# A change to a kernel

A Trainium2 kernel in raw Bass. Each change is traced through the code before it is run; then its result is given, and at the end why.

## The inputs

From the reference program:

~~~python
kernel_name = 'mk_flamingo_gated_d4_seqx_r8_94ecb7'
~~~

The reference program's inputs, by name, type and shape:

~~~text
x: float32 [64, 128, 128]
ctx_512: float32 [64, 77, 64]
g_xattn: float32 [4]
g_ffn: float32 [4]
L0_xattn_Wq: float32 [128, 128]
L0_xattn_Wkv: float32 [256, 64]
L0_xattn_Wo: float32 [128, 128]
L0_ffn_Wg: float32 [4, 128]
L0_ffn_bg: float32 [4]
L0_ffn_Wi: float32 [512, 128]
L0_ffn_Wo: float32 [128, 512]
L0_ffn_A: float32 [4, 4, 128]
L0_ffn_B: float32 [4, 512, 4]
L1_xattn_Wq: float32 [128, 1024]
L1_xattn_Wk: float32 [64, 1024]
L1_xattn_Wv: float32 [64, 1024]
L1_xattn_Wo: float32 [1024, 128]
L1_xattn_bo: float32 [128]
L1_ffn_Wg: float32 [128, 8]
L1_ffn_W1: float32 [8, 128, 512]
L1_ffn_W3: float32 [8, 128, 512]
L1_ffn_W2: float32 [8, 512, 128]
L2_xattn_Wq: float32 [128, 128]
L2_xattn_bq: float32 [128]
L2_xattn_Wk: float32 [64, 128]
L2_xattn_bk: float32 [128]
L2_xattn_Wv: float32 [64, 128]
L2_xattn_bv: float32 [128]
L2_xattn_Wo: float32 [128, 128]
L2_xattn_bo: float32 [128]
L2_ffn_gate_w: float32 [16, 128]
L2_ffn_w_gate: float32 [16, 128, 64]
L2_ffn_w_up: float32 [16, 128, 64]
L2_ffn_w_down: float32 [16, 64, 128]
L2_ffn_ws_gate: float32 [128, 64]
L2_ffn_ws_up: float32 [128, 64]
L2_ffn_ws_down: float32 [64, 128]
L3_xattn_ln1_g: float32 [128]
L3_xattn_ln1_b: float32 [128]
L3_xattn_ln2_g: float32 [128]
L3_xattn_ln2_b: float32 [128]
L3_xattn_a1_wq: float32 [16, 128, 32]
L3_xattn_a1_wk: float32 [16, 128, 32]
L3_xattn_a1_wv: float32 [16, 128, 32]
L3_xattn_a1_li1_w: float32 [512, 128]
L3_xattn_a1_li1_b: float32 [128]
L3_xattn_a1_lnx_g: float32 [128]
L3_xattn_a1_lnx_b: float32 [128]
L3_xattn_a1_lny_g: float32 [128]
L3_xattn_a1_lny_b: float32 [128]
L3_xattn_a1_ln3_g: float32 [128]
L3_xattn_a1_ln3_b: float32 [128]
L3_xattn_a1_li2_w: float32 [128, 512]
L3_xattn_a1_li2_b: float32 [512]
L3_xattn_a1_li3_w: float32 [512, 128]
L3_xattn_a1_li3_b: float32 [128]
L3_xattn_a2_wq: float32 [16, 128, 32]
L3_xattn_a2_wk: float32 [16, 64, 32]
L3_xattn_a2_wv: float32 [16, 64, 32]
L3_xattn_a2_li1_w: float32 [512, 128]
L3_xattn_a2_li1_b: float32 [128]
L3_xattn_a2_lnx_g: float32 [128]
L3_xattn_a2_lnx_b: float32 [128]
L3_xattn_a2_lny_g: float32 [64]
L3_xattn_a2_lny_b: float32 [64]
L3_xattn_a2_ln3_g: float32 [128]
L3_xattn_a2_ln3_b: float32 [128]
L3_xattn_a2_li2_w: float32 [128, 512]
L3_xattn_a2_li2_b: float32 [512]
L3_xattn_a2_li3_w: float32 [512, 128]
L3_xattn_a2_li3_b: float32 [128]
L3_ffn_cn_w1: float32 [128, 128]
L3_ffn_cn_b1: float32 [128]
L3_ffn_cn_w2: float32 [128, 64]
L3_ffn_cn_b2: float32 [64]
L3_ffn_cn_w3: float32 [64, 32]
L3_ffn_cn_b3: float32 [32]
L3_ffn_cn_w4: float32 [32, 1]
L3_ffn_cn_b4: float32 [1]
L3_ffn_gc_w1: float32 [128, 64]
L3_ffn_gc_b1: float32 [64]
L3_ffn_gc_w2: float32 [64, 32]
L3_ffn_gc_b2: float32 [32]
L3_ffn_gc_w3: float32 [32, 1]
L3_ffn_gc_b3: float32 [1]
L3_ffn_adaptive_range: float32 [1]
~~~

## The kernel

This version passes the check below. Parts that the changes do not touch are left out, as marked.

~~~python
from contextlib import ExitStack
import numpy as np
import concourse.bass as bass
from concourse import mybir
F32 = mybir.dt.float32
F16 = mybir.dt.float16
BF16 = mybir.dt.bfloat16
U32 = mybir.dt.uint32
ALU = mybir.AluOpType
ACT = mybir.ActivationFunctionType
AX = mybir.AxisListType.X
P = 128
# ... lines 13 to 46 left out
        steps[name] = (steps[name][0], steps[name][1] + 1)
# ... lines 48 to 50 left out
def nth(it, per=1, c=None, ago=0, back=0):
    value = it.b * per + ((per - 1 if c is None else c) + 1 - back - ago * per)
    return None if isinstance(value, int) and value <= 0 else value
def loads(it, per=1):
    return (it.half + 1) * (16 * per)
class Stage:
# ... lines 57 to 60 left out
    def sb(self, name, shape, dtype=F32):
        return self.ctx.enter_context(self.nc.sbuf_tensor(f"{self.name}_{name}", list(shape), dtype))
    def sb2(self, name, shape, dtype=F32):
        return [self.sb(f"{name}{i}", shape, dtype) for i in range(2)]
    def ps(self, name):
        return self.ctx.enter_context(self.nc.psum_tensor(f"{self.name}_{name}", [P, BANK], F32))
    def ps2(self, name):
        return self.ctx.enter_context(self.nc.psum_tensor(f"{self.name}_{name}", [P, 2 * BANK], F32))
# ... lines 69 to 83 left out
class LnFront:
    def __init__(self, st, g, ps_xT):
        self.g, self.ps_xT = g, ps_xT
        self.stats, self.mv = st.sb2("stats", [P, 6]), st.sb2("mv", [P, 2])
# ... lines 88 to 92 left out
    def statistics(self, dve, it):
# ... lines 94 to 102 left out
        dve.bn_aggr(self.mv[p][:, :], self.stats[p][:, :]).then_inc(self.s_mv, 1)
    def inverse_deviation(self, pool, it):
# ... lines 105 to 114 left out
    def normalize(self, dve, it):
        p = it.par
        dve.wait_ge(self.s_mv, nth(it))
        dve.wait_ge(self.s_rstd, nth(it))
        if (due := nth(it, ago=2)) is not None:
            dve.wait_ge(self.s_turned, due)
        dve.tensor_scalar(self.xn[p][:, :], self.g.x[:, bass.ts(it.b, P)], self.mv[p][:, 0:1],
                          self.rstd[p][:, 0:1], ALU.subtract, ALU.mult).then_inc(self.s_xn, 1)
    def turn(self, pe, it):
        pe.wait_ge(self.s_xn, nth(it))
        if (due := nth(it, ago=1)) is not None:
            pe.wait_ge(self.s_xT, due)
        pe.transpose(self.ps_xT, self.xn[it.par][:, :], self.g.ident[:, :]).then_inc(self.s_turned, 1)
    def fetch(self, act, it, used, per=1):
# ... lines 129 to 132 left out
class Softmax:
# ... lines 134 to 172 left out
    def turn(self, pe, it, c, ready=None, ready_per=None):
# ... lines 174 to 210 left out
class GroupFront:
    def __init__(self, st, g, ps_xT, split=True):
        self.g, self.ps_xT, self.split = g, ps_xT, split
        self.stats, self.mv = st.sb("stats", [P, GROUP, 6]), st.sb2("mv", [P, GROUP, 2])
# ... lines 215 to 221 left out
    def statistics(self, dve, it):
# ... lines 223 to 233 left out
    def inverse_deviation(self, pool, it):
        p = it.par
        pool.wait_ge(self.s_mv, nth(it))
        if (due := nth(it, ago=2)) is not None:
            pool.wait_ge(self.s_rstd, due)
        pool.tensor_tensor(self.ve[p][:, :], self.mv[p][:, :, 1], self.g.eps[:, :], ALU.add).then_inc(self.s_ve, 1)
        pool.wait_ge(self.s_ve, nth(it))
        if (due := nth(it, ago=2)) is not None:
            pool.wait_ge(self.s_xn, due)
        pool.tensor_tensor(self.rstd[p][:, :], self.ve[p][:, :], self.g.minus_half[:, :], ALU.pow).then_inc(self.s_rstd, 1)
    def normalize(self, dve, it):
        p = it.par
        dve.wait_ge(self.s_rstd, nth(it))
        if (due := nth(it, ago=2)) is not None:
            dve.wait_ge(self.s_turned, due)
        for j in range(GROUP):
            last = dve.tensor_scalar(self.xn[p][:, j * P:(j + 1) * P], self.g.x[:, bass.ts(it.b * GROUP + j, P)],
                                     self.mv[p][:, j, 0:1], self.rstd[p][:, j:j + 1], ALU.subtract, ALU.mult)
        last.then_inc(self.s_xn, 1)
    def turn(self, pe, it):
        pe.wait_ge(self.s_xn, nth(it))
        if (due := nth(it, ago=1)) is not None:
            pe.wait_ge(self.s_xT, due)
        for j in range(GROUP):
            last = pe.transpose(self.ps_xT[:, j * P:(j + 1) * P], self.xn[it.par][:, j * P:(j + 1) * P], self.g.ident[:, :])
        last.then_inc(self.s_turned, 1)
    def fetch(self, act, it, used, per=1):
# ... lines 261 to 271 left out
class Router:
    def __init__(self, st, g, experts, front, ps, wg, bias=None):
        E = self.E = experts
        self.g, self.front, self.ps, self.wg, self.bias = g, front, ps, wg, bias
        self.logits, self.act_in = st.sb("logits", [P, GROUP, E]), st.sb("act_in", [P, GROUP, E])
        self.act_out, self.sel = st.sb("act_out", [P, GROUP, E]), st.sb("sel", [P, GROUP, E])
        self.same, self.above = st.sb("same", [P, GROUP, E, E]), st.sb("above", [P, GROUP, E, E])
        self.before = st.sb("before", [P, E, E])
        self.rank, self.one = st.sb("rank", [P, GROUP, E]), st.sb("one", [P, GROUP])
# ... lines 281 to 298 left out
    def fetch(self, dve, it):
# ... lines 300 to 304 left out
        if self.bias is None:
            last = dve.tensor_copy(self.logits[:, :, :], src)
        else:
            last = dve.tensor_tensor(self.logits[:, :, :], src,
                                     self.bias[:, :].unsqueeze(1).to_broadcast([P, GROUP, E]), ALU.add)
        last.then_inc(self.s_in, 1)
    def less_maximum(self, dve, it):
        dve.drain()
        dve.tensor_reduce(self.one[:, :], self.logits[:, :, :], AX, ALU.max)
        dve.drain()
        dve.tensor_tensor(self.act_in[:, :, :], self.logits[:, :, :], self.wide(self.one), ALU.subtract).then_inc(self.s_less, 1)
# ... lines 316 to 321 left out
    def reciprocal_of_sum(self, dve, v, eps=None, times=None):
        dve.tensor_reduce(self.one[:, :], v[:, :, :], AX, ALU.add)
        dve.drain()
        if eps is not None:
            dve.tensor_scalar(self.one[:, :], self.one[:, :], eps, None, ALU.add)
            dve.drain()
        dve.reciprocal(self.one[:, :], self.one[:, :])
        dve.drain()
        if times is not None:
            dve.tensor_scalar(self.one[:, :], self.one[:, :], times, None, ALU.mult)
# ... lines 332 to 358 left out
def make_attention_constants(pool, g, s_made):
    n = 0
    pool.memset(g.piece_mask[:, :, :], 1.0).then_inc(s_made, 1)
    pool.memset(g.minus_one[:, :, :], 0.0).then_inc(s_made, 1)
    n += 2
    pool.wait_ge(s_made, n)
    for c in range(10):
        lo = piece_heads(c)[0]
        m = g.piece_mask[:, c, :]
        pool.affine_select(out=m, in_=m, compare_op=ALU.is_ge, fill=0.0, base=c * P - KEYS * lo,
                           pattern=[[-KEYS, 3]], channel_multiplier=1).then_inc(s_made, 1)
    for k in range(8):
        part, j = k // 4, k % 4
        v = g.minus_one[:, j, :]
        for q in range(4):
            pool.affine_select(out=v, in_=v, compare_op=ALU.not_equal, fill=-1.0, base=-(32 * q + 4 * part + j),
                               pattern=[[0, KEYS]], channel_multiplier=1).then_inc(s_made, 1)
            n += 1
            pool.wait_ge(s_made, n + 10)
    n += 10
    for c in range(10):
        lo = piece_heads(c)[0]
        m = g.piece_mask[:, c, :]
        pool.affine_select(out=m, in_=m, compare_op=ALU.is_ge, fill=0.0, base=KEYS - 1 - c * P + KEYS * lo,
                           pattern=[[KEYS, 3]], channel_multiplier=-1).then_inc(s_made, 1)
# ... lines 384 to 386 left out
def small_head_attention(nc, g, name, wq, wk, wv, wo, bq=None, bk=None, bv=None, bo=None, gate=0):
# ... lines 388 to 391 left out
    biased = bq is not None
    n = g.B // GROUP
    UNITS = [range(0, 4), range(4, 8), range(8, 10)]
    first_use = name == "l0x"
    with Stage(nc, name) as st:
# ... lines 397 to 414 left out
        fr = GroupFront(st, g, pa, split=False)
# ... lines 416 to 420 left out
        s_q, s_qhi, s_qlo, s_k, s_khi, s_klo, s_keys = [st.sem(k) for k in ("s_q", "s_qhi", "s_qlo", "s_k", "s_khi", "s_klo", "s_keys")]
# ... lines 422 to 428 left out
        if biased:
# ... lines 430 to 436 left out
        def slots(steps, order):
            out = []
            for j in range(GROUP):
                for step, lag, ago in [steps[k] for k in order[j].split()]:
                    out.append((lambda it, f=step, j=(j - ago) % GROUP: f(it, j), lag + (1 if j < ago else 0)))
            return out
        with nc.Block() as block:
# ... lines 444 to 458 left out
            def _(pool):
                for i in range(2):
                    for p in range(2):
                        pool.memset(v_lo[p][i][:, :, :, D:E1], 0.0).then_inc(s_set, 1)
                    pool.memset(mh[i][:, :, :], 0.0).then_inc(s_set, 1)
                pool.memset(none[:, :, :], 0.0).then_inc(s_set, 1)
# ... lines 465 to 475 stand in the diff
                                       ALU.subtract).then_inc(s_ctx_lo, 1)
                    pool.wait_ge(s_ctx_lo, nth(it))
                def spread(it, j):
# ... lines 479 to 487 left out
                    last.then_inc(s_keys, 1)
                def value_rest(it, i):
                    pool.wait_ge(s_vhi, nth(it, 2, i))
                    if (due := nth(it, 12, 6 * i + 5, ago=2)) is not None:
                        pool.wait_ge(s_weigh, due)
                    pool.tensor_tensor(v_lo[it.par][i][:, :, :, 0:D], v_f[i][:, :, :, :], v_hi[it.par][i][:, :, :, 0:D],
                                       ALU.subtract).then_inc(s_vlo, 1)
                def split_max(it, j, h):
# ... lines 496 to 500 left out
                    high, low = mh[p][:, 2 * h:2 * h + 2, 0:4], mh[p][:, 2 * h:2 * h + 2, 4:8]
                    pool.tensor_tensor(high, m, none[:, :, :], ALU.add).then_inc(s_mh, 1)
                    pool.wait_ge(s_mh, nth(it, 8, 2 * j + h))
                    pool.tensor_tensor(low, m, high, ALU.subtract).then_inc(s_ml, 1)
                def add_bias(it):
                    x = g.x[:, bass.ts(it.b, GROUP * P)].rearrange("p (j d) -> p j d", d=P)
                    if first_of(it):
                        pool.wait_ge(s_bias, 2)
# ... lines 509 to 522 stand in the diff
                if biased:
                    pe.matmul(y_p, bqkv_s[:, 2:3].to_broadcast([P, P]), wo_s[:, :], start=True, stop=True).then_inc(s_bvo, 1)
                    pe.wait_ge(s_bias, 1)
                def turn_x(it):
                    if (due := nth(it, 2, ago=1)) is not None:
                        pe.wait_ge(s_vf, due)
                    fr.turn(pe, it)
                def queries(it):
                    pe.wait_ge(fr.s_xT, nth(it))
                    pe.matmul(pa[:, :], wq_s[:, :], fr.xT[it.par][:, :], start=True, stop=True).then_inc(s_q, 1)
                def keys_of(it):
                    pe.wait_ge(s_ctx[it.par], loads(it, 2))
                    pe.wait_ge(s_qlo, nth(it))
                    pe.matmul(pa[:, 0:GROUP * KEYS], wk_s[:, :], ctx2[it.par][0:CTX, :, :].rearrange("c b t -> c (b t)"),
                              start=True, stop=True).then_inc(s_k, 1)
                def values(it, i):
# ... lines 539 to 555 left out
                def score(it, j, h):
                    p = j % 2
                    pe.wait_ge(s_keys, nth(it, 4, j))
# ... lines 559 to 570 left out
                def shift(it, j, h):
                    if first_of(it) and j == 0 and h == 0:
                        pe.wait_ge(g.s_made, CONSTANTS)
# ... lines 574 to 580 left out
                def turn(it, j, u):
# ... lines 582 to 592 left out
                def weigh(it, j, u):
# ... lines 594 to 602 left out
                    for k, c in enumerate(UNITS[u]):
                        rows = P if c < 9 else PIECE_LAST
                        a, z = piece_heads(c)
                        cols = po[:, a * E1:(z + 1) * E1]
                        for m, (pp, vv) in enumerate(((p_hi, v_hi), (p_hi, v_lo), (p_lo, v_hi))):
# ... lines 608 to 614 stand in the diff
                def turn_o(it, j):
                    pe.wait_ge(s_o, nth(it, 4, j))
                    pe.transpose(oT_p, o_s[j % 2][:, :], g.ident[:, :]).then_inc(s_oTp, 1)
# ... lines 618 to 636 stand in the diff
                act.activation(wv_a[:, :], wv2[:, :], ACT.Copy, scale=SPLIT).then_inc(s_wv, 1)
                act.wait_ge(g.s_made, CONSTANTS)
                for v in v_hi[0] + v_hi[1]:
                    for k in range(2):
                        act.activation(v[:, 10 * k:10 * k + 10, :, D], g.piece_mask[:, :, :], ACT.Copy, scale=SPLIT).then_inc(s_ones, 1)
                def context_high(it):
                    p = it.par
                    act.wait_ge(s_ctx[p], loads(it, 2))
                    if (due := nth(it, 2, ago=2)) is not None:
                        act.wait_ge(s_v, due)
                    act.copy(ctxT[p][:, :, :, :], ctx2[p][:, :, :].unsqueeze(2).to_broadcast([P, GROUP, 3, KEYS])).then_inc(s_ctx_hi, 1)
                def fetch_x(it):
                    fr.fetch(act, it, s_q)
                def fetch_q(it):
# ... lines 651 to 654 left out
                    if biased:
                        act.activation(q_hi[p][:, :], pa[:, :], ACT.Identity, bias=bqkv_s[:, 0:1]).then_inc(s_qhi, 1)
                    else:
                        act.copy(q_hi[p][:, :], pa[:, :]).then_inc(s_qhi, 1)
                def fetch_k(it):
                    p = it.par
                    act.wait_ge(s_k, nth(it))
                    if (due := nth(it, 4, ago=2)) is not None:
                        act.wait_ge(s_keys, due)
                    dst, src = k_hi[p][:, :, :].rearrange("p b t -> p (b t)"), pa[:, 0:GROUP * KEYS]
                    if biased:
                        act.activation(dst, src, ACT.Identity, bias=bqkv_s[:, 1:2]).then_inc(s_khi, 1)
                    else:
                        act.copy(dst, src).then_inc(s_khi, 1)
                def fetch_v(it, i):
                    act.wait_ge(s_vf, nth(it, 2, i))
                    if (due := nth(it, 12, 6 * i + 5, ago=2)) is not None:
                        act.wait_ge(s_weigh, due)
                    act.copy(v_hi[it.par][i][:, :, :, 0:D], v_f[i][:, :, :, :]).then_inc(s_vhi, 1)
# ... lines 674 to 685 left out
                def high(it, j, u):
                    act.wait_ge(s_turn, nth(it, 12, 3 * j + u))
                    if (due := nth(it, 12, 3 * j + u, back=3)) is not None:
                        act.wait_ge(s_weigh, due)
                    act.activation(p_hi[u][:, :], turned[u % 2][:, 0:len(UNITS[u]) * P], ACT.Copy, scale=SPLIT_EXP).then_inc(s_hi, 1)
                def fetch_o(it, j):
                    act.wait_ge(s_oTp, nth(it, 4, j))
# ... lines 693 to 708 stand in the diff
                dve.wait_ge(s_w, all_weights)
                dve.wait_ge(s_wv, 1)
                dve.scalar_tensor_tensor(wv_b[0:CTX, :], wv2[0:CTX, :], SPLIT, wv_a[0:CTX, :], ALU.mult, ALU.subtract).then_inc(s_wv, 1)
                dve.memset(wv_b[CTX:P, :], 0.0).then_inc(s_wv, 1)
                if biased:
# ... lines 714 to 717 left out
                def statistics(it):
                    if isinstance(it.b, int) and it.b == 1 and first_use:
                        dve.wait_ge(g.s_x_rest, 16)
                    fr.statistics(dve, it)
                def query_rest(it):
                    p = it.par
                    dve.wait_ge(s_qhi, nth(it))
                    if biased:
# ... lines 726 to 728 left out
                def key_rest(it):
# ... lines 730 to 732 left out
                    if biased:
# ... lines 734 to 736 left out
                def block_values(it, i):
                    if first_of(it) and i == 0:
                        dve.wait_ge(g.s_made, CONSTANTS)
# ... lines 740 to 751 left out
                def rest(it, j, u):
                    dve.wait_ge(s_hi, nth(it, 12, 3 * j + u))
                    dve.scalar_tensor_tensor(p_lo[u][:, :], turned[u % 2][:, 0:len(UNITS[u]) * P], SPLIT_EXP, p_hi[u][:, :],
                                             ALU.mult, ALU.subtract).then_inc(s_lo, 1)
                def divide(it, j):
# ... lines 757 to 766 left out
                def add(it, j):
                    x = g.x[:, bass.ts(it.b * GROUP + j, P)]
                    if biased:
# ... lines 770 to 785 stand in the diff
    n = g.B // GROUP
    with Stage(nc, "l0f") as st:
        wg, bg, wi = st.sb("wg", [P, E]), st.sb("bg", [P, E]), st.sb("wi", [P, F])
# ... lines 789 to 797 left out
        fr = GroupFront(st, g, ps_xT)
# ... lines 799 to 804 left out
        with nc.Block() as block:
# ... lines 806 to 816 left out
            def _(pool):
                pool.memset(zeros[:, :], 0.0).then_inc(s_zeros, 1)
                rt.make_before(pool)
                skewed(pool, n, [(lambda it: fr.inverse_deviation(pool, it), 0)], 2)
            @block.tensor
            def _(pe):
# ... lines 823 to 834 left out
                def turn(it, j):
                    pe.wait_ge(s_hs, nth(it, GROUP, j))
                    if (due := nth(it, GROUP, j, back=1)) is not None:
                        pe.wait_ge(s_hT, due)
                    for t in range(FT):
                        last = pe.transpose(ps_hT[:, t * P:(t + 1) * P], hs[j % 2][:, t * P:(t + 1) * P], g.ident[:, :])
                    last.then_inc(s_hTp, 1)
# ... lines 842 to 849 left out
                steps = {**numbered("hidden", lambda it, c: hidden(it, c // E, c % E), GROUP * E, 2),
                         **numbered("turn", turn, GROUP, 2), **numbered("down", down, GROUP, 2),
                         "turn_x": (lambda it: fr.turn(pe, it), 1), "score": (lambda it: rt.score(pe, it), 1)}
                later(steps, "turn3 down2 down3")
                skewed(pe, n, in_order(steps, "hidden0 hidden1 hidden2 turn3 hidden3 down2 turn_x hidden4 hidden5 score turn0 "
                                              "hidden6 hidden7 down3 hidden8 hidden9 hidden10 turn1 hidden11 down0 hidden12 "
                                              "hidden13 hidden14 hidden15 turn2 down1"), 6)
            @block.scalar
            def _(act):
# ... lines 859 to 874 left out
                steps = {**numbered("relu", lambda it, c: relu_(it, c // E, c % E), GROUP * E, 2),
                         **numbered("fetch", fetch_hT, GROUP, 2), "fetch_x": (lambda it: fr.fetch(act, it, s_h, 4 * GROUP), 1),
                         "exp": (lambda it: rt.function(act, it, ACT.Exp), 1)}
                later(steps, "fetch3")
                skewed(act, n, in_order(steps, "relu0 relu1 relu2 relu3 fetch3 fetch_x relu4 relu5 relu6 relu7 fetch0 relu8 relu9 "
                                               "relu10 relu11 fetch1 exp relu12 relu13 relu14 relu15 fetch2"), 6)
            @block.vector
            def _(dve):
# ... lines 883 to 890 left out
                def scores(it):
                    dve.wait_ge(rt.s_out, nth(it))
                    rt.reciprocal_of_sum(dve, rt.act_out, times=SPLIT ** -2)
                    dve.tensor_tensor(rt.act_in[:, :, :], rt.act_out[:, :, :], rt.wide(rt.one), ALU.mult)
# ... lines 895 to 918 left out
                steps = {**numbered("pair", lambda it, c: pair(it, c // 2, c % 2), 2 * GROUP, 2), **numbered("total", total, GROUP, 2),
                         **numbered("add", add, GROUP, 2), "normalize": (lambda it: fr.normalize(dve, it), 1),
                         "statistics": (lambda it: fr.statistics(dve, it), 0), "remainder": (lambda it: fr.remainder(dve, it), 1),
# ... lines 922 to 924 left out
                steps = in_order(steps, "normalize pair0 pair1 total0 add2 statistics pair2 pair3 total1 remainder add3 logits "
# ... lines 926 to 931 left out
def l1_ffn(nc, g, a):
# ... lines 933 to 937 left out
    CHOICES = 2 * GROUP
    with Stage(nc, "l1f") as st:
# ... lines 940 to 942 left out
        slots, route = st.sb("slots", [P, n * CHOICES], U32), st.sb("weights", [P, n * CHOICES])
# ... lines 944 to 946 left out
        route_tokens(nc, g, a, st, n, E, F, TILES, wg, w13, w2, split, slots, route, table,
                     s_g, s_w13, s_w2, s_whi, s_wlo)
        run_experts(nc, g, st, E, F, TILES, w2, split, parts, down_w, table)
        combine(nc, g, st, n, slots, route)
def route_tokens(nc, g, a, outer, n, E, F, TILES, wg, w13, w2, split, slots, route, table, s_g, s_w13, s_w2, s_whi, s_wlo):
    tokens = g.B * P
    CHOICES = 2 * GROUP
    STEPS = tokens // TILE
    xs = g.xs
    with Stage(nc, "l1r") as st:
        ps_xT, ps_lg, ps_pos = st.ps("xT"), st.ps("lg"), st.ps("pos")
        fr = GroupFront(st, g, ps_xT, split=False)
# ... lines 959 to 964 left out
        pair, one = st.sb("pair", [P, GROUP, 2]), st.sb("pair_sum", [P, GROUP])
# ... lines 966 to 971 left out
        with nc.Block() as block:
# ... lines 973 to 984 left out
            def _(pool):
# ... lines 986 to 998 left out
                def send(it):
                    pool.wait_ge(fr.s_xn, nth(it))
                    pool.wait_ge(s_slot, nth(it))
                    for j in range(GROUP):
                        for c in range(2):
                            k = it.b * CHOICES + 2 * j + c
                            pool.indirect_dma_start(
                                xs[:, :], bass.IndirectOffsetOnAxis(ap=slots[:, k:k + 1], axis=0),
# ... lines 1007 to 1051 left out
            def _(dve):
# ... lines 1053 to 1057 left out
                def normalize(it):
                    if (due := nth(it, ago=2)) is not None:
                        dve.wait_ge(s_sent[it.par], (it.half) * (16 * CHOICES))
                    fr.normalize(dve, it)
# ... lines 1062 to 1103 left out
                def address(it):
# ... lines 1105 to 1114 left out
                    dve.tensor_copy(slots[:, bass.ts(it.b, CHOICES)], index[:, :]).then_inc(s_slot, 1)
# ... lines 1116 to 1151 left out
def run_experts(nc, g, outer, E, F, TILES, w2, split, parts, down_w, table):
# ... lines 1153 to 1155 left out
    with Stage(nc, "l1e") as st:
# ... lines 1157 to 1165 left out
        with nc.Block() as block:
# ... lines 1167 to 1193 left out
            def _(pe):
                def turn(it):
                    p = it.par
                    pe.wait_ge(s_x[p], loads(it))
                    if (due := nth(it, ago=1)) is not None:
                        pe.wait_ge(s_lo, due)
                    for k in range(W // P):
                        last = pe.transpose(ps_xT[:, k * P:(k + 1) * P], x_in[p][:, k * P:(k + 1) * P], g.ident[:, :])
                    last.then_inc(s_turned, 1)
# ... lines 1203 to 1230 left out
            def _(act):
                def high(it):
                    p = it.par
                    act.wait_ge(s_turned, nth(it))
                    if (due := nth(it, FT, ago=2)) is not None:
                        act.wait_ge(s_up, due)
                    act.activation(xhi[p][:, :], ps_xT[:, :], ACT.Copy, scale=SPLIT).then_inc(s_hi, 1)
# ... lines 1238 to 1267 left out
def combine(nc, g, outer, n, slots, route):
    CHOICES = 2 * GROUP
# ... lines 1270 to 1298 left out
def l2_ffn(nc, g, a):
# ... lines 1300 to 1304 left out
    with Stage(nc, "l2f") as st:
# ... lines 1306 to 1314 left out
        fr = GroupFront(st, g, ps_xT)
# ... lines 1316 to 1323 left out
        with nc.Block() as block:
# ... lines 1325 to 1346 left out
            def _(pe):
# ... lines 1348 to 1365 left out
                def turn(it, k):
# ... lines 1367 to 1400 left out
            def _(act):
                def fetch_x(it):
                    fr.fetch(act, it, s_up, K)
                    if first_of(it):
                        act.wait_ge(s_w, 16 * len(weights))
                        for (hi, lo), routed, shared in ((parts[0], gate_w, sg), (parts[1], up_w, su)):
                            act.activation(hi[:, 0:E * M], routed[:, :], ACT.Copy, scale=SPLIT).then_inc(s_whi, 1)
                            act.activation(hi[:, E * M:], shared[:, :], ACT.Copy, scale=SPLIT).then_inc(s_whi, 1)
# ... lines 1409 to 1431 left out
            def _(dve):
# ... lines 1433 to 1446 left out
                def weigh(it):
# ... lines 1448 to 1452 left out
                    dve.tensor_tensor(rt.w[it.par][:, :, :], rt.act_in[:, :, :], rt.wide(rt.one), ALU.mult).then_inc(rt.s_w, 1)
# ... lines 1454 to 1477 left out
def l1_xattn(nc, g, a):
# ... lines 1479 to 1483 left out
    with Stage(nc, "l1x") as st:
# ... lines 1485 to 1495 left out
        pa, po, py = st.ps("pa"), st.ps("po"), st.ps("py")
# ... lines 1497 to 1506 left out
        with nc.Block() as block:
            @block.sync
            def _(sp):
# ... lines 1510 to 1512 left out
                def context(it):
# ... lines 1514 to 1518 left out
                    one = g.ctxT_d[:, bass.ds(it.b, 1), :].rearrange("c b t -> c (b t)")
                    sp.dma_start(pair_ctx[p][0:CTX, 0:KEYS], one).then_inc(s_ctx[p], 16)
                    sp.dma_start(pair_ctx[p][CTX:P, KEYS:2 * KEYS], one).then_inc(s_ctx[p], 16)
# ... lines 1522 to 1524 left out
            def _(pool):
# ... lines 1526 to 1528 left out
                def add_bias(it):
                    x = g.x[:, bass.ts(it.b, P)]
                    pool.wait_ge(ln.s_xn, nth(it))
                    pool.tensor_tensor(x, x, bo[:, :], ALU.add).then_inc(s_bo, 1)
# ... lines 1533 to 1535 left out
            def _(pe):
# ... lines 1537 to 1550 left out
                def turn(it):
                    if (due := nth(it, 2, ago=1)) is not None:
                        pe.wait_ge(s_qT, due)
                    ln.turn(pe, it)
                def queries(it, c):
                    if c == 0:
                        pe.wait_ge(ln.s_xT, nth(it))
                    else:
                        pe.wait_ge(s_qT, nth(it, 2, 0))
                    for k in range(4):
                        last = pe.matmul(pa[:, k * P:(k + 1) * P], qk[:, (4 * c + k) * P:(4 * c + k + 1) * P],
                                         ln.xT[it.par][:, :], start=True, stop=True)
                    last.then_inc(s_q, 1)
# ... lines 1564 to 1579 left out
                def turn_o(it, c):
# ... lines 1581 to 1591 left out
                def output(it):
# ... lines 1593 to 1603 left out
            def _(act):
# ... lines 1605 to 1619 left out
                def fetch_o(it, c):
# ... lines 1621 to 1631 left out
            def _(dve):
                dve.wait_ge(s_w, 16 * len(weights))
                dve.tensor_scalar(bo[:, :], bo[:, :], g.gates[:, 1:2], None, ALU.mult).then_inc(s_gated_bo, 1)
                def divide(it, c):
# ... lines 1636 to 1664 left out
class Norm:
    def __init__(self, st, g, name, rows, width):
        self.g, self.rows, self.width = g, rows, width
        self.stats, self.mv = st.sb(f"{name}_st", [rows, 6]), st.sb2(f"{name}_mv", [rows, 2])
# ... lines 1669 to 1671 left out
    def statistics(self, dve, it, src):
        if (due := nth(it, ago=2)) is not None:
            dve.wait_ge(self.s_hat, due)
        if (due := nth(it, ago=2)) is not None:
            dve.wait_ge(self.s_ve, due)
        dve.sem_inc(self.s_pass, 1)
        dve.bn_stats(self.stats[:, :], src)
        dve.drain()
        dve.bn_aggr(self.mv[it.par][:, :], self.stats[:, :]).then_inc(self.s_mv, 1)
        dve.drain()
    def inverse_deviation(self, pool, it):
        p, r = it.par, self.rows
        pool.wait_ge(self.s_mv, nth(it))
        if (due := nth(it, ago=2)) is not None:
            pool.wait_ge(self.s_rstd, due)
        pool.tensor_tensor(self.ve[p][:, :], self.mv[p][:, 1:2], self.g.eps[0:r, 0:1], ALU.add).then_inc(self.s_ve, 1)
        pool.wait_ge(self.s_ve, nth(it))
        if (due := nth(it, ago=2)) is not None:
            pool.wait_ge(self.s_hat, due)
        pool.tensor_tensor(self.rstd[p][:, :], self.ve[p][:, :], self.g.minus_half[0:r, 0:1], ALU.pow).then_inc(self.s_rstd, 1)
# ... lines 1692 to 1695 left out
def l3_attention(nc, g, a, name, pre, first):
    D = 32
    G4 = P // D
    J = HEADS // G4
# ... lines 1700 to 1702 left out
    with Stage(nc, name) as st:
        wq, wk, wv = st.sb("wq", [P, HEADS * D]), st.sb("wk", [C, HEADS * D]), st.sb("wv", [C, HEADS * D])
        li1, bias, col = st.sb("li1", [P, J, P]), st.sb("bias", [P, P]), st.sb("col", [P, 4])
# ... lines 1706 to 1728 left out
        s_turn, s_xT, s_q, s_qT, s_k, s_kT, s_v, s_vals, s_keys = [
            st.sem(n) for n in ("s_turn", "s_xT", "s_q", "s_qT", "s_k", "s_kT", "s_v", "s_vals", "s_keys")]
# ... lines 1731 to 1741 left out
        with nc.Block() as block:
# ... lines 1743 to 1753 left out
            def _(pool):
# ... lines 1755 to 1760 left out
                def spread(it):
# ... lines 1762 to 1764 left out
                    pool.tensor_tensor(keys[it.par][:, :, :, :],
                                       kT[it.par][:, :, :].unsqueeze(2).to_broadcast([P, J, G4, T]),
                                       g.head32[:, :].unsqueeze(1).unsqueeze(3).to_broadcast([P, J, G4, T]),
                                       ALU.mult).then_inc(s_keys, 1)
                def begin_y(it):
                    if first_of(it):
                        pool.wait_ge(s_w, all_weights)
                    pool.tensor_tensor(g.y[:, bass.ts(it.b, P)], z(it), bias[:, :], ALU.add).then_inc(s_bias, 1)
# ... lines 1773 to 1786 left out
            def _(pe):
                def turn(it):
# ... lines 1789 to 1797 left out
                def queries(it):
                    if first_of(it):
                        pe.wait_ge(s_w, all_weights)
                    pe.wait_ge(s_xT, nth(it))
                    for j in range(J):
                        last = pe.matmul(pa[:, j * P:(j + 1) * P], wq[:, j * P:(j + 1) * P], xT[it.par][:, :], start=True, stop=True)
                    last.then_inc(s_q, 1)
                def keys_of(it):
                    pe.wait_ge(s_qT, nth(it))
                    for j in range(J):
                        last = pe.matmul(pa[:, j * T:(j + 1) * T], wk[:, j * P:(j + 1) * P], yT[it.par][:, :], start=True, stop=True)
                    last.then_inc(s_k, 1)
                def values(it):
                    pe.wait_ge(s_kT, nth(it))
                    pe.matmul(pa[0:T, :], yT[it.par][:, :], wv[:, :], start=True, stop=True).then_inc(s_v, 1)
                def score(it, c):
                    pe.wait_ge(s_keys, nth(it))
# ... lines 1815 to 1830 left out
                def turn_o(it):
# ... lines 1832 to 1835 left out
                def output(it):
# ... lines 1837 to 1851 left out
            def _(act):
                act.wait_ge(s_w, all_weights)
                def fetch_x(it):
# ... lines 1855 to 1862 left out
                    act.activation(yT[p][:, :], src, ACT.Identity, bias=col[0:C, 3:4], scale=col[0:C, 2:3]).then_inc(s_xT, 1)
# ... lines 1864 to 1868 left out
                def fetch_k(it):
                    act.wait_ge(s_k, nth(it))
                    if (due := nth(it, ago=2)) is not None:
                        act.wait_ge(s_keys, due)
                    act.copy(kT[it.par][:, :, :].rearrange("p j t -> p (j t)"), pa[:, 0:J * T]).then_inc(s_kT, 1)
                def fetch_v(it):
                    act.wait_ge(s_v, nth(it))
                    if (due := nth(it, 4, ago=2)) is not None:
                        act.wait_ge(sm.s_values, due)
                    if first:
                        act.copy(vals[it.par][:, :], pa[0:T, :]).then_inc(s_vals, 1)
                    else:
                        act.activation(vhi[it.par][:, :], pa[0:T, :], ACT.Copy, scale=SPLIT).then_inc(s_vhi, 1)
                def fetch_o(it):
# ... lines 1883 to 1896 left out
            def _(dve):
# ... lines 1898 to 1936 left out
                def divide(it):
# ... lines 1938 to 1948 left out
                def add(it):
                    y = g.y[:, bass.ts(it.b, P)]
                    if first:
                        dve.tensor_tensor(y, z(it), bias[:, :], ALU.add).then_inc(s_bias, 1)
# ... lines 1953 to 1968 left out
class GroupNorm:
    def __init__(self, st, g, name):
        self.g, self.stats, self.mv = g, st.sb(f"{name}_st", [P, GROUP, 6]), st.sb2(f"{name}_mv", [P, GROUP, 2])
# ... lines 1972 to 1974 left out
    def statistics(self, dve, it, src):
# ... lines 1976 to 1986 left out
    def inverse_deviation(self, pool, it):
        p = it.par
        pool.wait_ge(self.s_mv, nth(it))
        if (due := nth(it, ago=2)) is not None:
            pool.wait_ge(self.s_rstd, due)
        pool.tensor_tensor(self.ve[p][:, :], self.mv[p][:, :, 1], self.g.eps[:, :], ALU.add).then_inc(self.s_ve, 1)
        pool.wait_ge(self.s_ve, nth(it))
        if (due := nth(it, ago=2)) is not None:
            pool.wait_ge(self.s_hat, due)
        pool.tensor_tensor(self.rstd[p][:, :], self.ve[p][:, :], self.g.minus_half[:, :], ALU.pow).then_inc(self.s_rstd, 1)
# ... lines 1997 to 2002 left out
def l3_mlp(nc, g, a, name, pre, first):
# ... lines 2004 to 2007 left out
    with Stage(nc, name) as st:
# ... lines 2009 to 2031 left out
        with nc.Block() as block:
# ... lines 2033 to 2060 left out
            def _(pe):
                def turn(it):
                    pe.wait_ge(n3.s_hat, nth(it))
                    if (due := nth(it, ago=1)) is not None:
                        pe.wait_ge(s_yT, due)
                    for j in range(GROUP):
                        last = pe.transpose(ps_t[:, j * P:(j + 1) * P], yh[it.par][:, j * P:(j + 1) * P], g.ident[:, :])
                    last.then_inc(s_turn, 1)
# ... lines 2069 to 2075 left out
                def output(it, j):
# ... lines 2077 to 2087 left out
            def _(act):
                act.wait_ge(s_w, all_weights)
                def fetch(it):
# ... lines 2091 to 2093 left out
                    act.activation(yT[it.par][:, :], ps_t[:, :], ACT.Identity, bias=col[:, 1:2], scale=col[:, 0:1]).then_inc(s_yT, 1)
                def gelu(it, t):
# ... lines 2096 to 2098 left out
                    act.activation(hT[it.par][:, t, :], ps_h[t][:, :], ACT.Gelu, bias=b2[:, t:t + 1]).then_inc(s_hT, 1)
# ... lines 2100 to 2135 left out
def l3_ffn(nc, g, a):
# ... lines 2137 to 2141 left out
    with Stage(nc, "l3f") as st:
        w1, w2, w3, w4 = st.sb("w1", [P, P]), st.sb("w2", [P, H2]), st.sb("w3", [H2, H3]), st.sb("w4", [H3, 1])
        v1, v2, v3 = st.sb("v1", [P, H2]), st.sb("v2", [H2, H3]), st.sb("v3", [H3, 1])
# ... lines 2145 to 2159 left out
        fr = GroupFront(st, g, ps_xT, split=False)
# ... lines 2161 to 2176 left out
        with nc.Block() as block:
# ... lines 2178 to 2192 left out
            def _(pe):
# ... lines 2194 to 2201 left out
                def global1(it):
# ... lines 2203 to 2205 left out
                    pe.matmul(ps_g[0:H2, 0:GROUP], v1[:, :], mean[:, :], start=True, stop=True).then_inc(s_g1p, 1)
# ... lines 2207 to 2213 left out
                def turn(it, k):
                    pe.wait_ge(s_u[k - 1], nth(it))
                    if (due := nth(it, ago=1)) is not None:
                        pe.wait_ge(s_th[k], due)
                    for j in range(GROUP):
                        last = pe.transpose(ps_a[k][:, j * P:(j + 1) * P], u[k][it.par][:, j * P:(j + 1) * P], g.ident[:, :])
                    last.then_inc(s_uTp[k], 1)
# ... lines 2221 to 2243 left out
                steps = {"turn_x": (lambda it: fr.turn(pe, it), 1), "mean": (mean_token, 1), "global1": (global1, 1),
                         "global2": (global2, 1), "global3": (global3, 1)}
                for k in range(CYC):
                    for name, f in (("layer1", layer1), ("layer2", layer2), ("layer3", layer3), ("layer4", layer4)):
                        steps[f"{name}_{k}"] = (lambda it, k=k, f=f: f(it, k), LAG[k])
                    if k:
                        steps[f"turn{k}"] = (lambda it, k=k: turn(it, k), LAG[k])
                skewed(pe, n, in_order(steps, "turn1 layer1_0 turn2 layer1_2 layer1_1 mean turn_x layer2_0 layer2_2 layer2_1 "
                                              "layer3_0 layer3_2 global1 layer3_1 global2 layer4_0 layer4_2 layer4_1 global3"), 6)
            @block.scalar
            def _(act):
# ... lines 2255 to 2259 left out
                def gelu1(it, k):
# ... lines 2261 to 2263 left out
                    act.activation(h1[k][:, :], ps_b[k][:, :], ACT.Gelu, bias=b1[:, 0:1]).then_inc(s_h1[k], 1)
                def gelu2(it, k):
# ... lines 2266 to 2268 left out
                    act.activation(h2[k][:, :], ps_a[k][0:H2, :], ACT.Gelu, bias=b2[:, 0:1]).then_inc(s_h2[k], 1)
                def gelu3(it, k):
# ... lines 2271 to 2273 left out
                    act.activation(h3[k][:, :], ps_b[k][0:H3, :], ACT.Gelu, bias=b3[:, 0:1]).then_inc(s_h3[k], 1)
                def tanh(it, k):
# ... lines 2276 to 2278 left out
                    act.activation(th[k][:, :], ps_a[k][:, 0:GROUP], ACT.Tanh, bias=half[:, 0:1], scale=0.5).then_inc(s_th[k], 1)
# ... lines 2280 to 2285 left out
                def global1(it):
                    act.wait_ge(s_g1p, nth(it))
                    act.activation(gh1[:, :], ps_g[0:H2, 0:GROUP], ACT.Gelu, bias=c1[:, 0:1]).then_inc(s_g1, 1)
                def global2(it):
                    act.wait_ge(s_g2p, nth(it))
                    act.activation(gh2[:, :], ps_g[0:H3, 0:GROUP], ACT.Gelu, bias=c2[:, 0:1]).then_inc(s_g2, 1)
                def global3(it):
# ... lines 2293 to 2295 left out
                    act.activation(gth[:, :], ps_g[:, 0:GROUP], ACT.Tanh, bias=half[:, 1:2], scale=0.5).then_inc(s_gth, 1)
                steps = {"fetch_x": (lambda it: fr.fetch(act, it, s_h1p[0]), 1), "fetch_mean": (fetch_mean, 1),
# ... lines 2298 to 2303 left out
                skewed(act, n, in_order(steps, "fetch1 fetch2 gelu1_0 fetch_x gelu1_2 gelu1_1 gelu2_0 fetch_mean gelu2_2 gelu2_1 "
                                               "gelu3_0 global1 gelu3_2 global2 gelu3_1 tanh_0 tanh_1 global3 tanh_2"), 6)
            @block.vector
            def _(dve):
# ... lines 2308 to 2349 left out
                def normalize(it):
                    if (due := nth(it, ago=2)) is not None:
                        dve.wait_ge(s_u[0], due)
                    if (due := nth(it, ago=2)) is not None:
                        dve.wait_ge(s_meanp, due)
                    fr.normalize(dve, it)
                    if first_of(it):
                        constants()
                steps = {**{f"couple{k}": (lambda it, k=k: couple(it, k), LAG[k]) for k in range(CYC)}, "add": (add, LAG[2]),
                         "base": (coupling_base, 1), "normalize": (normalize, 1), "statistics": (lambda it: fr.statistics(dve, it), 0)}
                skewed(dve, n, in_order(steps, "normalize statistics couple0 couple1 couple2 base add"), 6)
class Globals:
    pass
def build(nc, a, out, stages):
# ... lines 2364 to 2366 left out
    with ExitStack() as ctx:
        def sb(name, shape):
            return ctx.enter_context(nc.sbuf_tensor(name, shape, F32))
# ... lines 2370 to 2374 left out
        g.s_made = ctx.enter_context(nc.semaphore("s_made"))
# ... lines 2376 to 2382 left out
        with Stage(nc, "init") as st:
            s_in, s_set, s_ident, s_gates, s_x = st.sem("s_in"), st.sem("s_set"), st.sem("s_ident"), st.sem("s_gates"), st.sem("s_x")
            with nc.Block() as block:
# ... lines 2386 to 2398 left out
                def _(pool):
# ... lines 2400 to 2413 left out
                        pool.affine_select(out=m[:, :], in_=m[:, :], compare_op=ALU.is_ge, fill=0.0,
                                           base=w - 1, pattern=[[w, k]], channel_multiplier=-1).then_inc(s_ident, 1)
                        n += 1
# ... lines 2417 to 2423 stand in the diff
    small_head_attention(nc, g, "l0x", a["L0_Wq"], a["L0_Wk"], a["L0_Wv"], a["L0_Wo"], gate=0)
def l2_xattn(nc, g, a):
    small_head_attention(nc, g, "l2x", a["L2_Wq"], a["L2_Wk"], a["L2_Wv"], a["L2_Wo"],
# ... lines 2427 to 2487 left out
~~~

## The check

Each version is built for the chip and then run in the instruction-level simulator with its race detector on. The run must end, and the outputs must be finite and agree with the reference within bounds. A version can fail by a data race, a semaphore race, a deadlock, NaN or inf, wrong values, a read of memory that it has not written, or a refusal by the build. The simulator fills memory that was never written with NaN and refuses most reads of bytes that still belong to an earlier tile. The race detector takes semaphore waits and drains, with what follows from them, as order. Queue order serves between TensorE's matmuls and transposes, except in the row-tile case below; on another engine it does not order a compute instruction's write after an earlier compute instruction's read, whatever the distance. It also counts as data races, when nothing orders them, two engines on one PSUM bank and 32-partition quadrant, reads included; two matmuls from different row tiles of one tiling mode into one bank and quadrant; and two Pool instructions in which different Q7 cores both read or both write the same 16 partitions, the cores being counted from each operand's start partition. A wait on an engine's compute instruction covers its earlier compute instructions. Most reads of SBUF or PSUM bytes last written under another tensor's name are refused, padding included.

## Change 1, to the kernel above

~~~diff
--- before.py
+++ after.py
@@ -465,11 +465,15 @@
                 pool.memset(blank[:, :], 0.0).then_inc(s_set, 1)
                 pool.wait_ge(s_set, 8)
                 pool.sem_inc(s_set, 1)
+                if first_use:
+                    make_attention_constants(pool, g, g.s_made)
                 def context_rest(it):
                     p = it.par
                     pool.wait_ge(s_ctx_hi, nth(it))
                     pool.wait_ge(fr.s_rstd, nth(it))
-                    if (due := nth(it, 8, 3, ago=1)) is not None:
+                    if (due := nth(it, 4, 0, ago=1)) is not None:
+                        pool.wait_ge(s_keys, due)
+                    if (due := nth(it, 8, 7, ago=2)) is not None:
                         pool.wait_ge(s_ml, due)
                     lo = ctxT[p][CTX:P, :, :, :]
                     pool.tensor_tensor(lo, ctx2[p][CTX:P, :, :].unsqueeze(2).to_broadcast([CTX, GROUP, 3, KEYS]), lo,
@@ -509,14 +513,14 @@
                     pool.wait_ge(fr.s_xn, nth(it))
                     pool.tensor_tensor(x, x, bvo_s[:, :].unsqueeze(1).to_broadcast([P, GROUP, P]), ALU.add).then_inc(s_bo, 1)
                 steps = {"maxA": (lambda it, j: split_max(it, j, 0), 2, 0), "maxB": (lambda it, j: split_max(it, j, 1), 2, 0)}
-                one = {"deviation": (lambda it, j: fr.inverse_deviation(pool, it), 0, 0), "rest": (lambda it, j: context_rest(it), 1, 0),
-                       "bias": (lambda it, j: add_bias(it), 1, 0), "value0": (lambda it, j: value_rest(it, 0), 1, 0),
+                one = {"deviation": (lambda it, j: fr.inverse_deviation(pool, it), 0, 0), "rest": (lambda it, j: context_rest(it), 0, 0),
+                       "bias": (lambda it, j: add_bias(it), 1, 0), "value0": (lambda it, j: value_rest(it, 0), 2, 0),
                        "value1": (lambda it, j: value_rest(it, 1), 2, 0), "next": (lambda it, j: spread(it, 0), 1, 0),
                        "s1": (lambda it, j: spread(it, 1), 2, 0), "s2": (lambda it, j: spread(it, 2), 2, 0),
                        "s3": (lambda it, j: spread(it, 3), 2, 0)}
                 steps.update(one)
-                skewed(pool, n, slots(steps, ["maxA value1 maxB s1", "maxA maxB rest s2 " + ("bias" if biased else ""),
-                                              "maxA maxB deviation s3", "maxA maxB next value0"]), 6)
+                skewed(pool, n, slots(steps, ["maxA s1 maxB value0", "maxA deviation s2 maxB value1",
+                                              "maxA s3 maxB " + ("bias" if biased else ""), "maxA next maxB rest"]), 6)
             @block.tensor
             def _(pe):
                 pe.wait_ge(s_w, all_weights)
@@ -608,7 +612,7 @@
                             v = vv[it.par][i][0:rows, 10 * (j % 2) + c, 0:z - a + 1, :].rearrange("p i e -> p (i e)")
                             last = pe.matmul(cols, pp[u][0:rows, at(k)], v, start=(c == 0 and m == 0), stop=(c == 9 and m == 2),
                                              skip_group_check=True)
-                        if c < 9:
+                        if u < 2:
                             pe.matmul(po[:, HEADS * E1:BANK], blank[:, 0:P], blank[:, HEADS * E1:BANK], start=False, stop=False,
                                       skip_group_check=True)
                     last.then_inc(s_weigh, 1)
@@ -618,19 +622,19 @@
                 def output(it, j):
                     pe.wait_ge(s_oT, nth(it, 4, j))
                     pe.matmul(y_p, oT[j % 2][:, :], wo_s[:, :], start=True, stop=True).then_inc(s_y, 1)
-                steps = {"x": (lambda it, j: turn_x(it), 1, 0), "q": (lambda it, j: queries(it), 1, 0), "k": (lambda it, j: keys_of(it), 1, 0),
-                         "v0": (lambda it, j: values(it, 0), 1, 0), "v1": (lambda it, j: values(it, 1), 2, 0),
-                         "turn_o": (turn_o, 2, 2), "output": (output, 2, 2)}
+                steps = {"x": (lambda it, j: turn_x(it), 0, 0), "q": (lambda it, j: queries(it), 1, 0), "k": (lambda it, j: keys_of(it), 1, 0),
+                         "v0": (lambda it, j: values(it, 0), 1, 0), "v1": (lambda it, j: values(it, 1), 1, 0),
+                         "turn_o": (turn_o, 2, 1), "output": (output, 2, 1)}
                 for h, half_name in enumerate("AB"):
                     steps["score" + half_name] = (lambda it, j, h=h: score(it, j, h), 2, 0)
                     steps["mt" + half_name] = (lambda it, j, h=h: turn_max(it, j, h), 2, 0)
                     steps["shift" + half_name] = (lambda it, j, h=h: shift(it, j, h), 2, 0)
                 for u in range(3):
-                    steps[f"turn{u}"] = (lambda it, j, u=u: turn(it, j, u), 2, 1)
+                    steps[f"turn{u}"] = (lambda it, j, u=u: turn(it, j, u), 2, 1 if u else 0)
                     steps[f"weigh{u}"] = (lambda it, j, u=u: weigh(it, j, u), 2, 1)
-                fronts = ["v1 x", "q", "k", "v0"]
-                skewed(pe, n, slots(steps, ["scoreA turn0 turn_o scoreB output " + f + " mtA turn1 weigh0 shiftA mtB turn2 shiftB weigh1 weigh2"
-                                            for f in fronts]), 6)
+                fronts = [("", "q"), ("", "k"), ("", "v0"), ("v1", "x")]
+                skewed(pe, n, slots(steps, ["scoreA turn1 turn2 weigh0 mtA weigh1 shiftA weigh2 scoreB turn0 " + mid +
+                                            " turn_o mtB output shiftB " + end for mid, end in fronts]), 6)
             @block.scalar
             def _(act):
                 act.wait_ge(s_w, all_weights)
@@ -693,16 +697,16 @@
                     if (due := nth(it, 4, j, back=2)) is not None:
                         act.wait_ge(s_y, due)
                     act.copy(oT[j % 2][:, :], oT_p).then_inc(s_oT, 1)
-                steps = {"c": (lambda it, j: context_high(it), 1, 0), "x": (lambda it, j: fetch_x(it), 1, 0),
+                steps = {"c": (lambda it, j: context_high(it), 0, 0), "x": (lambda it, j: fetch_x(it), 1, 0),
                          "q": (lambda it, j: fetch_q(it), 1, 0), "k": (lambda it, j: fetch_k(it), 1, 0),
-                         "v0": (lambda it, j: fetch_v(it, 0), 1, 0), "v1": (lambda it, j: fetch_v(it, 1), 2, 0), "o": (fetch_o, 2, 2)}
+                         "v0": (lambda it, j: fetch_v(it, 0), 2, 0), "v1": (lambda it, j: fetch_v(it, 1), 2, 0), "o": (fetch_o, 2, 1)}
                 for h, half_name in enumerate("AB"):
                     steps["m" + half_name] = (lambda it, j, h=h: fetch_max(it, j, h), 2, 0)
                     steps["exp" + half_name] = (lambda it, j, h=h: exponential(it, j, h), 2, 0)
                 for u in range(3):
-                    steps[f"high{u}"] = (lambda it, j, u=u: high(it, j, u), 2, 1)
-                fronts = ["v1 x", "c q", "k", "v0"]
-                skewed(act, n, slots(steps, ["o high0 " + f + " mA high1 expA mB high2 expB" for f in fronts]), 6)
+                    steps[f"high{u}"] = (lambda it, j, u=u: high(it, j, u), 2, 1 if u else 0)
+                fronts = [("x", "v0"), ("q", "v1"), ("k", ""), ("", "c")]
+                skewed(act, n, slots(steps, [begin + " high1 high2 mA expA " + mid + " high0 o mB expB" for begin, mid in fronts]), 6)
             @block.vector
             def _(dve):
                 dve.tensor_reduce(four[:, :], g.head8[:, :].rearrange("p (a b) -> p b a", b=4), AX, ALU.max).then_inc(s_four, 1)
@@ -770,16 +774,17 @@
                         dve.wait_ge(s_bo, nth(it))
                     dve.wait_ge(s_y, nth(it, 4, j))
                     dve.scalar_tensor_tensor(x, y_p, g.gates[:, gate:gate + 1], x, ALU.mult, ALU.add).then_inc(s_x, 1)
-                steps = {"stats": (lambda it, j: statistics(it), 0, 0), "norm": (lambda it, j: fr.normalize(dve, it), 1, 0),
+                steps = {"stats": (lambda it, j: statistics(it), 0, 0), "norm": (lambda it, j: fr.normalize(dve, it), 0, 0),
                          "q": (lambda it, j: query_rest(it), 1, 0), "k": (lambda it, j: key_rest(it), 1, 0),
-                         "v0": (lambda it, j: block_values(it, 0), 1, 0), "v1": (lambda it, j: block_values(it, 1), 2, 0),
-                         "divide": (divide, 2, 2), "add": (add, 2, 2)}
+                         "v0": (lambda it, j: block_values(it, 0), 1, 0), "v1": (lambda it, j: block_values(it, 1), 1, 0),
+                         "divide": (divide, 2, 1), "add": (add, 2, 1)}
                 for h, half_name in enumerate("AB"):
                     steps["max" + half_name] = (lambda it, j, h=h: maximum(it, j, h), 2, 0)
                 for u in range(3):
-                    steps[f"rest{u}"] = (lambda it, j, u=u: rest(it, j, u), 2, 1)
-                fronts = ["norm v1", "q", "k stats", "v0"]
-                skewed(dve, n, slots(steps, ["divide maxA rest0 maxB add " + f + " rest1 rest2" for f in fronts]), 6)
+                    steps[f"rest{u}"] = (lambda it, j, u=u: rest(it, j, u), 2, 1 if u else 0)
+                fronts = [("", "", "stats"), ("q", "", "norm"), ("k", "", ""), ("v0", "v1", "")]
+                skewed(dve, n, slots(steps, ["maxA rest1 rest2 " + begin + " maxB divide rest0 " + mid + " add " + end
+                                             for begin, mid, end in fronts]), 6)
 def l0_ffn(nc, g, a):
     E, R, F = 4, 4, 512
     FT = F // P
@@ -2417,7 +2422,6 @@
                     pool.wait_ge(s_ident, n)
                     pool.tensor_copy(g.ident16[:, :], g.ident[:, :]).then_inc(s_ident, 1)
                     pool.wait_ge(s_ident, n + 1)
-                    make_attention_constants(pool, g, g.s_made)
         for s in stages:
             s(nc, g, a)
 def l0_xattn(nc, g, a):
~~~

### Trace

1. Hunks in order.
   - Pool setup: `make_attention_constants` now runs in the l0x Pool stream when `first_use`. It touches `g.piece_mask`, `g.minus_one`, `g.s_made`.
   - `context_rest`: the self-wait `s_ml` (8,3,ago 1) becomes `s_keys` (4,0,ago 1) plus `s_ml` (8,7,ago 2).
   - Pool order: `rest` lag 1→0, `value0` 1→2, slots reordered.
   - `weigh`: the blank matmul is guarded by `u < 2`, not `c < 9` (bank `po`).
   - PE: `x` lag 0, `v1` lag 1, `turn_o`/`output` one slot old, `turn0` in its own slot, new order.
   - ACT: `c` lag 0, `v0` lag 2, `o` one slot old, `high0` own slot.
   - DVE: `norm` lag 0, `v1` lag 1, `divide`/`add` one slot old, `rest0` own slot.
   - Init: the old call is removed.

2. Constants. Does a reader see unmade bytes? ACT has `act.wait_ge(g.s_made, CONSTANTS)` before reading `piece_mask`. PE `shift` waits at its first trip, and DVE `block_values` waits at `first_of(it) and i == 0`. The Pool routine waits only on its own `s_made` increments, so it needs no other engine. The Pool memsets ahead of it number 4+2+1+1 = 8, matching `wait_ge(s_set, 8)`. The l2x stage skips the call and uses the finished tensors. Closed by those three waits.

3. Pool core overlap. `lo = ctxT[p][CTX:P, ...]` starts at a later partition, so its cores differ from those of full-height Pool work; earlier Pool work must be waited for.
   - Tick 0: `deviation(0)`, then `rest(0)`. `wait_ge(fr.s_rstd, 1)` covers the deviation and all setup before it, including the last affine_selects.
   - Tick 1: slot 2 may run `bias(0)`, slot 3 runs `next` = spread(0,0), then `rest(1)`. The `s_keys` due value is 4+1-4 = 1, exactly spread(0,0), which covers earlier work. The `s_ml` value is 16-8-8 = 0, so None, and no split has run.
   - Tick 2: slot 3 is maxA(0,3), spread(1,0), maxB(0,3), rest(2). `s_ml` due is 16+8-16 = 8, the last split of trip 0.
   - Tick 10: `s_ml` due is 72 = 8*9, the splits of trips 0 to 8, the last one just issued.
   - Drain ticks have no `rest`.
   After it, `pool.wait_ge(s_ctx_lo, nth(it))` fences the next Pool instruction. Every tick is fenced on both sides.

4. Is `ctxT[p]` overwritten early? `context_high(t)` runs in tick t slot 3 and waits `s_v` for 2(t-2)+2 increments. Values(t-2) is issued on PE in tick t-1. The low half follows through `s_ctx_hi`. Values(t-1) come in tick t slots 2 and 3, after rest(t-1) in tick t-1. No read precedes its write, and no cycle appears.

5. Front through `pa`. PE issues x(t) at the end of tick t, then q, k, v0 at the ends of slots 0, 1, 2 of tick t+1 and v1 mid slot 3.
   - DVE stats(t) slot 0, Pool deviation(t) slot 1, DVE norm(t) end of slot 1: `s_rstd` arrives.
   - x(t) waits `s_vf` for 2t, the block of v1(t-1), mid slot 3 on DVE and ahead of that slot's `add`.
   - q: ACT slot 1 begin, DVE slot 1 begin; PE `keys_of` waits `s_qlo` at slot 1 end.
   - k: ACT and DVE slot 2 begin; DVE v0 is slot 3 begin.
   The chain is acyclic. The x data at b=1 is still guarded, since stats(1) waits `s_x_rest` ahead of norm(1).

6. Values. DVE writes `v_f` for trip t-1 in tick t slot 3. ACT v0/v1 and Pool value0/value1 take it in tick t+1 slots 0 and 1. Weigh of token group j=0 falls in slot 1 and j=2 (i=1) in slot 3, so the operands are issued first. The next `block_values` comes in slot 3 of that tick, after both readers. Its waits lie in omitted lines 740 to 751; the order suits them without a cycle. `v_hi` and `v_lo` are guarded by `s_weigh` two trips back.

7. Token pipeline, slot j. PE: scoreA, turn1/turn2(j-1), weigh0, mtA, weigh1, shiftA, weigh2, scoreB, turn0(j), turn_o(j-1), mtB, output, shiftB.
   - ACT high1, high2 precede mA; DVE rest1, rest2 precede maxB. Weigh1 and weigh2 therefore get `s_lo`.
   - turn0(j) reuses `turned[0]` after turn2(j-1); rest2(j-1) is already earlier on DVE.
   - The count 3j+u keeps its order: turn0(j), turn1(j), turn2(j), turn0(j+1).
   - high0(j) waits `s_weigh` back 3, weigh0(j-1), earlier in the same PE slot.
   - divide(j-1) sits after maxB and before rest0; turn_o needs it, then ACT `o`, then output, then DVE `add`. No cycle.

8. Can turn0(j) hang on exponentials? It precedes mtB and shiftB of the same j, so it may wait only for half A. expA depends on shiftA, already issued. Unit 0 is pieces 0 to 3, 512 columns. Ten pieces with the last partial hold more than 9*128 = 1152 columns, so half A exceeds 576, enough if the halves are equal. Whether the wait in lines 582 to 592 counts only half A is not printed. A full-j wait would deadlock; the printed lines do not show one.

9. Blank matmul. For units 0 and 1 all c are below 9, so both guards agree. For unit 2, c=8 loses its blank and c=9 never had one. `blank` is zero and its columns start at `HEADS * E1`, beyond the head sums. The head groups still open with `start=(c == 0 and m == 0)`, which clears the bank's bits, and all heads' columns follow in PE order. Nothing summed is lost.

10. PSUM sharing by `oT_p` and `y_p`: their banks are in omitted lines. If they share `po`, turn_o follows divide through `s_o`, and output follows ACT's read through `s_oT`. Weigh(j) still comes one slot after add(j-1), the same distance as before (formerly weigh(j) slot j+1, add(j-1) slot j+1, with output ahead of it). A wait on the preceding add stays satisfiable. The guard itself is not printed.

11. Weighing. No printed line gives a certain fault. The open risks are the half-A wait of turn0, then bank sharing. The riskiest new access is the offset-partition `context_rest` beside other Pool work, closed by the `s_keys` and `s_ml` waits whose values fit at ticks 0, 1, 2 and 10. The forecast is a pass, with the omitted waits as the remaining doubt.

Verdict before the run: it passes the check (chance of passing: 71 in 100).

### Result

The version passed the check. It also gave the right result on a Trainium2 chip.

## Why change 1 passed

A near version failed with a data race:

~~~text
RaceCondition: Serialization hazard (Pool instruction with Q7 core 4 reading SBUF partitions 64-79 then Pool instruction with Q7 core 0 reading SBUF partitions 64-79): the earlier instruction is Pool instruction #86 and engine Pool is only synchronized with Pool instructions through #84 when the current instruction issues; two Q7 cores both reading, or both writing, the same 16 SBUF partitions at the same time can corrupt data and hang the Pool engine (seen on trn2 hardware). Make the Pool engine wait for the earlier instruction's completion before it issues the current one.
Earlier instruction:
[cut]
~~~

From that version to this one:

~~~diff
--- before.py
+++ after.py
@@ -472,4 +472,6 @@
                     pool.wait_ge(s_ctx_hi, nth(it))
                     pool.wait_ge(fr.s_rstd, nth(it))
+                    if (due := nth(it, 4, 0, ago=1)) is not None:
+                        pool.wait_ge(s_keys, due)
                     if (due := nth(it, 8, 7, ago=2)) is not None:
                         pool.wait_ge(s_ml, due)
~~~

The place most easily broken is `context_rest`. Its operands begin at `CTX`, so Q7 cores are counted from there: core 0 reads partitions 64-79, which core 4 reads in full-height Pool work. The message states the deciding rule: Pool must wait for such an earlier instruction to complete. The Trainium skill's GPSIMD page agrees that consecutive Pool instructions are no barrier between cores.

The new last slot is `maxA next maxB rest`. On tick 1 the splits have not begun (lag 2), so `spread(0, 0)` stands directly before `context_rest(1)`. There `nth(it, 8, 7, ago=2)` is 16-8-8 = 0, hence no `s_ml` wait, and `s_rstd` reaches only `inverse_deviation(1)`. The added `s_keys` wait is 4+1-4 = 1, precisely `spread(0, 0)`. From tick 2 `s_ml` is due 8t-8: 8 at tick 2, the last split just issued. Afterwards `pool.wait_ge(s_ctx_lo, nth(it))` fences the next instruction.

The near version lacks only the `s_keys` wait. Its message has Pool synchronized through #84 while #86 is open; the message does not name the pair, which is likely the last instruction of `spread(0, 0)` and `context_rest(1)`. In the kernel before the change, `rest` followed `maxA maxB` in slot 1, where `nth(it, 8, 3, ago=1)` covered the last split.

The trace in hindsight. The forecast was right. Step 3 decided it: `s_keys` due 1 on tick 1, `s_ml` None there, then 8 at tick 2 and 72 at tick 10, all of which recount correctly.

Step 10 is false where it says "the same distance as before". Formerly `add` and `output` had ago 2 and `weigh` ago 1, so add(j-1) and weigh(j) fell in the same slot; now add(j-1) falls in slot j and weigh(j) in slot j+1.

Steps 6, 8 and 10 leaned on left-out lines: the `block_values` guards, the wait of `turn`, and the banks of `oT_p` and `y_p`. The pass settles that none of these deadlocks or races under the check; the chip run gave the right result.

To carry over. When a Pool instruction with a shifted start partition is moved behind different neighbours, compute its waits on the first trips too: where a completion wait is None there, another wait or an explicit drain must cover the Pool instruction just before it if different Q7 cores both read or both write the same 16 partitions in the two.
